# A change to a kernel

A Trainium2 kernel in raw Bass. Each change is traced through the code before it is run; then its result is given, and at the end why.

## The inputs

The reference program's inputs, by name, type and shape:

~~~text
x: float32 [16, 128, 128]
ctx_768: float32 [16, 128, 96]
L0_attn_Wq: float32 [128, 128]
L0_attn_bq: float32 [128]
L0_attn_Wk: float32 [128, 128]
L0_attn_bk: float32 [128]
L0_attn_Wv: float32 [128, 128]
L0_attn_bv: float32 [128]
L0_attn_Wo: float32 [128, 128]
L0_attn_bo: float32 [128]
L0_xattn_Wq: float32 [128, 512]
L0_xattn_Wk: float32 [96, 512]
L0_xattn_Wv: float32 [96, 512]
L0_xattn_Wo: float32 [512, 128]
L0_xattn_bo: float32 [128]
L0_ffn_Wg: float32 [16, 128]
L0_ffn_We_gate: float32 [16, 64, 128]
L0_ffn_We_up: float32 [16, 64, 128]
L0_ffn_We_down: float32 [16, 128, 64]
L0_ffn_Ws_gate: float32 [256, 128]
L0_ffn_Ws_up: float32 [256, 128]
L0_ffn_Ws_down: float32 [128, 256]
L0_ffn_Wsg: float32 [1, 128]
L1_attn_W_K: float32 [16, 64, 128]
L1_attn_W_Q: float32 [16, 64, 128]
L1_attn_W_V: float32 [16, 64, 128]
L1_attn_W_O: float32 [128, 1024]
L1_xattn_Wq: float32 [128, 128]
L1_xattn_Wk: float32 [128, 96]
L1_xattn_Wv: float32 [128, 96]
L1_xattn_Wo: float32 [128, 128]
L1_ffn_centroids: float32 [8, 128]
L1_ffn_W1: float32 [8, 128, 512]
L1_ffn_b1: float32 [8, 512]
L1_ffn_W2: float32 [8, 512, 128]
L1_ffn_b2: float32 [8, 128]
~~~

## The kernel

This version passes the check below. Parts that the changes do not touch are left out, as marked.

~~~python
from contextlib import ExitStack
import concourse.bass as bass
from concourse import mybir
F32 = mybir.dt.float32
BF16 = mybir.dt.bfloat16
F32R = mybir.dt.float32r
U32 = mybir.dt.uint32
ALU = mybir.AluOpType
ACT = mybir.ActivationFunctionType
AX = mybir.AxisListType
P = 128
NB = 16
CTX = 96
GB = 4
NG = NB // GB
EPS = 1e-5
NEG = -1e30
E0, E1 = 16, 8
NC0 = 10
G0 = E0 + 1
def wait(eng, sem, value):
    if isinstance(value, int) and value <= 0:
        return
    eng.wait_ge(sem, value)
# ... lines 25 to 29 left out
    def sem(self, name):
        self.phase_sems.append(self.nc.alloc_semaphore(name))
        return self.phase_sems[-1]
    def clear(self):
        for s in self.cleared:
            self.nc.release_semaphore(s)
        for s in self.phase_sems:
            self.nc.gpsimd.sem_clear(s)
        self.phase_sems, self.cleared = [], self.phase_sems
# ... lines 39 to 57 left out
def loop_groups(eng, body):
    body(0)
    with eng.Fori(1, NG) as g:
        body(g)
def attention(K, name, heads, hd, causal, wq, wk, wv, wo, bq=None, bk=None, bv=None, bo=None,
# ... lines 63 to 68 left out
    scale = float(hd) ** -0.5
# ... lines 70 to 76 left out
    with ExitStack() as ctx:
        def sb(n, shape, dt=F32):
            return ctx.enter_context(nc.sbuf_tensor(f"{name}_{n}", shape, dt))
        def sem(n):
            return K.sem(f"{name}_{n}")
        st, mv, ve, rs = sb("st", [P, 6]), sb("mv", [P, 2]), sb("ve", [P, 1]), sb("rs", [P, 1])
        carrier = sb("carrier", [P, 1])
        xn, xT = sb("xn", [P, P]), sb("xT", [P, 2, P])
        cb = sb("cb", [P, 2, P]) if cross else xT
        qT = sb("qT", [P, 2, nt, P])
# ... lines 87 to 90 left out
        pT = sb("pT", [P, 2, 4, P])
        oT = sb("oT", [P, nt, P])
        negmax, total, rtotal = sb("negmax", [P, 4, 4]), sb("total", [P, 4, 4]), sb("rtotal", [P, 4, 4])
        zeroed, stats, rooted = sem("zeroed"), sem("stats"), sem("rooted")
        normed, turned, x_turned = sem("normed"), sem("turned"), sem("x_turned")
        ctx_loaded = [sem("ctx_loaded0"), sem("ctx_loaded1")]
        q_made, k_made, v_made = sem("q_made"), sem("k_made"), sem("v_made")
        q_kept, k_kept, k_kept2, v_kept = sem("q_kept"), sem("k_kept"), sem("k_kept2"), sem("v_kept")
        scored, maxed, exped, inverted, scaled = (sem(n) for n in ("scored", "maxed", "exped", "inverted", "scaled"))
        p_turned, attended, o_kept, projected, added = (
            sem(n) for n in ("p_turned", "attended", "o_kept", "projected", "added"))
        p_kept = [sem("p_kept0"), sem("p_kept1")]
        block = ctx.enter_context(nc.Block())
# ... lines 104 to 218 left out
            def turn_p(b, j):
                wait(pe, scaled, quad(b, j) + 1)
                wait(pe, p_kept[j % 2], kept_p(b, j) - 1)
                for h in range(4):
                    mm = pe.transpose(tr[j % 2][:, h * P:(h + 1) * P], p[:, slot(b, j), h, :], K.ident[:, :])
                mm.then_inc(p_turned, 1)
# ... lines 225 to 330 left out
            def project(b):
                wait(dve, projected, b.n + 1)
                xb = K.x[:, seq(b.n), :].rearrange("p a d -> p (a d)")
                nc.vector.tensor_tensor(xb, bank_of("o")[:, 0:P], xb, ALU.add).then_inc(added, 1)
# ... lines 335 to 345 left out
            def score(b, j):
                if not j and not (b - 1).inside():
                    return
                b, j = (b, j - 1) if j else (b - 1, nq - 1)
                divide(b, j)
# ... lines 351 to 355 left out
            def turn_p(b, j):
                if isinstance(b.n, int) and b.n == NB - 1 and j == nq - 2:
                    divide(b, nq - 1)
# ... lines 359 to 364 left out
            def _(sp):
                for to, source, loaded in later:
                    sp.dma_start(to, source).then_inc(loaded, 16)
        if cross:
            @block.sync
            def _(sp):
                def make_k(b):
                    wait(sp, v_made, b.n - 1)
                    sp.dma_start(cb[:, b.par, :], ctxT[:, seq(b.n), :].rearrange("p a d -> p (a d)")).then_inc(ctx_loaded[b.par], 16)
                run(sp, make_k=make_k)
        @block.scalar
        def _(act):
# ... lines 377 to 390 left out
            def turn_p(b, j):
                if j % 2:
                    wait(act, p_turned, quad(b, j) + 1)
                    wait(act, attended, quad(b, j) - 1)
                    nc.scalar.activation(pT[:, 1, :, :].rearrange("p h q -> p (h q)"), tr[1][:, :],
                                         ACT.Copy).then_inc(p_kept[1], 1)
            def attend(b, j):
                if j < nq - 1:
                    return
                wait(act, attended, nq * (b.n + 1))
                wait(act, projected, b.n)
                for n in range(hb):
                    w = min(4, nt)
                    dst = oT[:, 4 * n:4 * n + w, :].rearrange("p t d -> p (t d)")
                    if small:
                        nc.scalar.activation(dst, ov[n][:, 0:w * P], ACT.Identity, bias=bv[:, 0:1]).then_inc(o_kept, 1)
                    else:
                        nc.scalar.activation(dst, ov[n][:, 0:w * P], ACT.Copy).then_inc(o_kept, 1)
            act.wait_ge(zeroed, 2)
            for s, n in weights:
# ... lines 411 to 420 stand in the diff
        def sem(s):
            return K.sem(f"{name}_{s}")
# ... lines 423 to 432 stand in the diff
            for s, c in weights:
                pe.wait_ge(s, c)
            for g in range(NG + 1):
# ... lines 436 to 486 stand in the diff
                    if wr is not None:
# ... lines 488 to 515 stand in the diff
        def sb(s, shape, dt=F32):
            return ctx.enter_context(nc.sbuf_tensor(f"{name}_{s}", shape, dt))
        def sem(s):
            return K.sem(f"{name}_{s}")
        e, prob = sb("e", [P, NB, E]), sb("prob", [P, NB, E])
        z, mx, tot = sb("z", [P, NB]), sb("mx", [P, NB]), sb("tot", [P, NB])
        top, idx, idxf = sb("top", [P, NB, 8]), sb("idx", [P, NB, 8], U32), sb("idxf", [P, NB, 8])
        hot0, hot1 = sb("hot0", [P, NB, E]), sb("hot1", [P, NB, E])
        G = E + 1 if shared else E
# ... lines 525 to 533 stand in the diff
        @block.scalar
        def _(act):
            if shared:
                act.wait_ge(shifted, 1)
                nc.scalar.activation(z[:, :], logits[:, :, E], ACT.Exp, scale=-1.0)
                nc.scalar.activation(prob[:, :, :], e[:, :, :], ACT.Exp).then_inc(exped, 1)
            else:
                nc.scalar.activation(e[:, :, :], logits[:, :, :], ACT.Exp, scale=-1.0).then_inc(exped, 1)
        @block.vector
        def _(dve):
            done = [0]
            def link(ins):
                done[0] += 1
                ins.then_inc(chain, 1)
                dve.wait_ge(chain, done[0])
# ... lines 549 to 573 left out
            last = nc.vector.tensor_tensor(gates[:, :, 0:E], hot0[:, :, :], over(mx[:, :]), ALU.mult)
            if shared:
                link(nc.vector.tensor_scalar(z[:, :], z[:, :], 1.0, None, ALU.add))
                last = nc.vector.reciprocal(gates[:, :, E], z[:, :])
            last.then_inc(routed, 1)
# ... lines 579 to 625 stand in the diff
    W = GB * P
    with ExitStack() as ctx:
        def sb(s, shape, dt=F32):
            return ctx.enter_context(nc.sbuf_tensor(f"{name}_{s}", shape, dt))
        def sem(s):
            return K.sem(f"{name}_{s}")
        silu, prod, hidden = sb("silu", [P, 2, W]), sb("prod", [P, 2, W]), sb("hidden", [P, 2, W])
        high, low = sb("high", [P, 2, W], F32R), sb("low", [P, 2, W], F32R)
        yT = sb("yT", [P, W])
        gated, raised, spread, silued, produced, weighed, parted_high, parted_low, multiplied = (
            sem(s) for s in ("gated", "raised", "spread", "silued", "produced", "weighed", "parted_high",
                             "parted_low", "multiplied"))
        y_kept, y_turned, added = sem("y_kept"), sem("y_turned"), sem("added")
        block = ctx.enter_context(nc.Block())
# ... lines 640 to 692 left out
        def _(dve):
            def add(g):
                wait(dve, y_turned, g + 1)
                xg = K.x[:, bass.ds(g * GB, GB), :]
                nc.vector.tensor_tensor(xg, out_ps[:, :].rearrange("p (i d) -> p i d", i=GB), xg, ALU.add).then_inc(added, 1)
            def group(g):
                for c in range(NC0):
# ... lines 700 to 711 left out
                    nc.vector.tensor_copy(high[:, c % 2, :], hidden[:, c % 2, :]).then_inc(parted_high, 1)
# ... lines 713 to 717 left out
        def _(pool):
            def group(g):
                for c in range(NC0):
                    before(pool, parted_high, g, c, 0)
                    before(pool, multiplied, g, c, 2)
# ... lines 723 to 729 stand in the diff
    up_ps, spread_ps, down_ps, out_ps = K.bank[0:4], K.bank[4:6], K.bank[6], K.bank[7]
    with ExitStack() as ctx:
        def sb(s, shape, dt=F32):
            return ctx.enter_context(nc.sbuf_tensor(f"{name}_{s}", shape, dt))
        def sem(s):
            return K.sem(f"{name}_{s}")
        geluT, hidden = sb("geluT", [P, 4, W]), sb("hidden", [P, 4, W])
        high, low = sb("high", [P, 4, W], F32R), sb("low", [P, 4, W], F32R)
        yT = sb("yT", [P, W])
        raised, gelued, spread, weighed, parted_high, parted_low, multiplied = (
            sem(s) for s in ("raised", "gelued", "spread", "weighed", "parted_high", "parted_low", "multiplied"))
        y_kept, y_turned, added = sem("y_kept"), sem("y_turned"), sem("added")
        block = ctx.enter_context(nc.Block())
        LAG = 3
        def before(eng, sem, g, c, k):
            wait(eng, sem, NT * g + c - k + 1)
        @block.tensor
        def _(pe):
            def up(g, c):
                e = c // 4
                before(pe, gelued, g, c, 4)
                part_matmul(pe, up_ps[c % 4][:, :], [w[:, c * P:(c + 1) * P] for w in w1],
                            [x[:, bass.ds(g * W, W)] for x in K.xsplit]).then_inc(raised, 1)
                if c % 4 == 0:
                    before(pe, weighed, g, c, 5)
                    pe.matmul(spread_ps[e % 2][:, :], sel[:, e * P:(e + 1) * P], gT[:, bass.ds(g * W, W)],
                              start=True, stop=True).then_inc(spread, 1)
            def down(g, c):
# ... lines 758 to 765 stand in the diff
                    mm = pe.transpose(out_ps[:, i * P:(i + 1) * P], yT[:, i * P:(i + 1) * P], K.ident[:, :])
                mm.then_inc(y_turned, 1)
            def group(g):
                for c in range(NT):
# ... lines 770 to 797 left out
            def add(g):
                wait(dve, y_turned, g + 1)
                xg = K.x[:, bass.ds(g * GB, GB), :]
                nc.vector.tensor_tensor(xg, out_ps[:, :].rearrange("p (i d) -> p i d", i=GB), xg, ALU.add).then_inc(added, 1)
# ... lines 802 to 808 left out
            def part(g, c):
                before(dve, weighed, g, c, 0)
                before(dve, multiplied, g, c, 4)
                nc.vector.tensor_copy(high[:, c % 4, :], hidden[:, c % 4, :]).then_inc(parted_high, 1)
# ... lines 813 to 821 left out
        def _(pool):
            def group(g):
                for c in range(NT):
                    before(pool, parted_high, g, c, 0)
                    before(pool, multiplied, g, c, 4)
                    nc.gpsimd.tensor_tensor(low[:, c % 4, :], hidden[:, c % 4, :], high[:, c % 4, :].bitcast(F32),
                                            ALU.subtract).then_inc(parted_low, 1)
            loop_groups(pool, group)
        @block.sync
        def _(sp):
            for g in range(NG):
                sp.wait_ge(added, g + 1)
# ... lines 834 to 960 stand in the diff
        def sb(n, shape, dt=F32):
            return ctx.enter_context(nc.sbuf_tensor(n, shape, dt))
        def sem(n):
            return ctx.enter_context(nc.semaphore(n))
        K.bank = [ctx.enter_context(nc.psum_tensor(f"bank{i}", [P, 512], F32)) for i in range(8)]
        K.x = sb("x_sb", [P, NB, P])
        K.ctxT = sb("ctxT_sb", [P, NB, P])
        K.ident, K.identb = sb("ident_sb", [P, P]), sb("identb", [P, P], BF16)
        mask, K.maskb = sb("mask_sb", [P, P]), sb("maskb", [P, 4, P], BF16)
        K.headmask, K.iota = sb("headmask_sb", [P, 16]), sb("iota_sb", [P, 16])
        K.ones, K.mean = sb("ones", [1, P]), sb("mean", [P, P])
        K.mhalf = sb("mhalf", [P, NB])
        K.xsplit = [sb("x_high", [P, NB * P], F32R), sb("x_low", [P, NB * P], F32R)]
        logits0, gates0 = sb("logits0", [P, NB, G0]), sb("gates0", [P, NB, G0])
# ... lines 975 to 980 stand in the diff
        w, loaded = {}, {}
        layer0 = ctx.enter_context(ExitStack())
        with nc.Block() as block:
            groups = {"self0": ["a_w", "a_b", "a_bo"], "cross0": ["c_wq", "c_wkv", "c_wo", "c_bo"],
                      "ffn0": ["f_wr", "f_wgu", "f_wd", "f_sel"], "self1": ["s_wqkv", "s_wo"],
                      "cross1": ["t_wqo", "t_wkv"], "ffn1": ["m_wr", "m_w1", "m_b1", "m_w2", "m_b2", "m_sel"]}
            for gname in ("self1", "cross1", "ffn1", "self0", "cross0", "ffn0"):
                loaded[gname] = (sem(f"loaded_{gname}"), 16 * len(groups[gname]))
                for n in groups[gname] if gname != "ffn1" else ():
                    scope = ctx if gname in ("self1", "cross1") else layer0
                    w[n] = scope.enter_context(nc.sbuf_tensor(f"{n}_sb", list(A[n].shape), F32))
            @block.sync
            def _(sp):
                for g in range(NG):
                    sp.dma_start(K.x[:, GB * g:GB * (g + 1), :],
                                 A["x"][GB * g:GB * (g + 1), :, :].rearrange("b t d -> t b d")).then_inc(K.x_loaded[g], 16)
            @block.scalar
            def _(act):
                for n, t in (("ident", K.ident), ("mask", mask), ("headmask", K.headmask), ("iota", K.iota)):
                    act.dma_start(t[:, :], A[n]).then_inc(consts_loaded, 16)
                for n in groups["self0"]:
                    act.dma_start(w[n][:, :], A[n]).then_inc(loaded["self0"][0], 16)
# ... lines 1003 to 1014 left out
        tiles = lambda t, n: t[:, :].rearrange("p (t d) -> p t d", t=n)
# ... lines 1016 to 1027 left out
                def part(n, width):
                    return [parts.enter_context(nc.sbuf_tensor(f"{n}_{k}", [P, width], F32R)) for k in ("high", "low")]
# ... lines 1030 to 1041 left out
            w[n] = sb(f"{n}_sb", list(A[n].shape))
        later = [(w[n][:, :], A[n], loaded["ffn1"][0]) for n in groups["ffn1"]]
        if phases > 3:
            s = w["s_wqkv"]
            attention(K, "self1", 16, 64, True, s[:, 0:1024], s[:, 1024:2048], s[:, 2048:3072],
# ... lines 1047 to 1074 stand in the diff
                    for gname, (q, n) in loaded.items():
                        if gname != "ffn1" or phases > 3:
                            sp.wait_ge(q, n)
                    sp.dma_start(out.rearrange("b t d -> t b d"), K.x[:, :, :]).then_inc(stored, 16)
                    sp.wait_ge(stored, 16)
def layout(inputs):
    import numpy as np
    I = {k: np.asarray(v) for k, v in inputs.items()}
# ... lines 1083 to 1086 left out
    L = {"x": I["x"], "ctxT": pad(I["ctx_768"].transpose(2, 0, 1))}
# ... lines 1088 to 1098 left out
    L["s_wqkv"] = np.concatenate([I["L1_attn_" + n].reshape(-1, P) for n in ("W_Q", "W_K", "W_V")], 0).T
    L["s_wo"] = rows(I["L1_attn_W_O"].T)
    L["t_wqo"] = np.concatenate([I["L1_xattn_Wq"].T, I["L1_xattn_Wo"].T], 1)
    L["t_wkv"] = pad(np.concatenate([I["L1_xattn_Wk"].T, I["L1_xattn_Wv"].T], 1))
    L["m_wr"] = I["L1_ffn_centroids"].T
# ... lines 1104 to 1110 stand in the diff
    L["headmask"] = (i[:, None] // 8 == np.arange(16)[None, :]).astype(np.float32)
    L["iota"] = np.tile(np.arange(16, dtype=np.float32), (P, 1))
    part_row = i[:, None] % 32 + np.where(i[:, None] < 96, 0, P)
    L["f_sel"] = (np.minimum(np.arange(NC0 * P) // 64, E0)[None, :] == part_row).astype(np.float32)
# ... lines 1115 to 1128 left out
~~~

## The check

Each version is built for the chip and then run in the instruction-level simulator with its race detector on. The run must end, and the outputs must be finite and agree with the reference within bounds. A version can fail by a data race, a semaphore race, a deadlock, NaN or inf, wrong values, a read of memory that it has not written, or a refusal by the build. The simulator fills memory that was never written with NaN and refuses most reads of bytes that still belong to an earlier tile.

## Change 1, to the kernel above

~~~diff
--- before.py
+++ after.py
@@ -411,10 +411,15 @@
                 act.wait_ge(s, n)
             run(act, score=score, attend=attend, **({} if small else {"make_k": make_k}),
                 **({"turn_p": turn_p} if p_on_act else {}))
-def normalise(K, name, xT=None, split=None, logits=None, wr=None, n=0, weights=(), weights_split=(), casts=()):
+def pieces(weights_split, g):
+    for tensors in weights_split:
+        n = tensors[0].shape[-1] // NG
+        yield [t[:, g * n:(g + 1) * n] for t in tensors]
+def normalise(K, name, xT=None, split=None, logits=None, wr=None, n=0, weights=(), weights_split=(), casts=(),
+              thirds=None):
     nc = K.nc
     W = GB * P
-    turned_ps, logit_ps = K.bank[0:2], K.bank[2:4]
+    turned_ps, product_ps, logit_ps = K.bank[0:2], K.bank[2:4], K.bank[4:6]
     with ExitStack() as ctx:
         def sb(s, shape, dt=F32):
             return ctx.enter_context(nc.sbuf_tensor(f"{name}_{s}", shape, dt))
@@ -423,10 +428,13 @@
         st, mv = sb("st", [P, NB, 6]), sb("mv", [P, NB, 2])
         ve, rs, xn = sb("ve", [P, NB]), sb("rs", [P, NB]), sb("xn", [P, 2, GB, P])
         xg = sb("xg", [P, 2, W]) if split else None
+        product = sb("product", [n, 2, W]) if split else None
         stats, rooted = sem("stats"), sem("rooted")
         normed, turned, kept, parted_high, parted_low = (
             sem(s) for s in ("normed", "turned", "kept", "parted_high", "parted_low"))
-        multiplied, saved, weights_high = sem("multiplied"), sem("saved"), sem("weights_high")
+        multiplied, product_kept, product_turned, saved = (
+            sem(s) for s in ("multiplied", "product_kept", "product_turned", "saved"))
+        weights_high, third = sem("weights_high"), sem("third")
         block = ctx.enter_context(nc.Block())
         @block.tensor
         def _(pe):
@@ -436,51 +444,59 @@
                 if g < NG:
                     pe.wait_ge(normed, g + 1)
                     wait(pe, kept, g - 1)
+                    if split:
+                        wait(pe, parted_high, g - 1)
                     for i in range(GB):
                         mm = pe.transpose(turned_ps[g % 2][:, i * P:(i + 1) * P], xn[:, g % 2, i, :], K.ident[:, :])
                     mm.then_inc(turned, 1)
                 if wr is not None and g:
                     pe.wait_ge(kept, g)
+                    wait(pe, product_kept, g - 2)
+                    pe.matmul(product_ps[(g - 1) % 2][0:n, :], wr, xg[:, (g - 1) % 2, :],
+                              start=True, stop=True).then_inc(multiplied, 1)
+                    pe.wait_ge(product_kept, g)
                     wait(pe, saved, g - 2)
                     for i in range(GB):
-                        mm = pe.matmul(logit_ps[(g - 1) % 2][:, 32 * i:32 * i + n],
-                                       xg[:, (g - 1) % 2, i * P:(i + 1) * P], wr, start=True, stop=True)
-                    mm.then_inc(multiplied, 1)
+                        mm = pe.transpose(logit_ps[(g - 1) % 2][:, 32 * i:32 * i + n],
+                                          product[:, (g - 1) % 2, i * P:(i + 1) * P], K.ident[0:n, 0:n])
+                    mm.then_inc(product_turned, 1)
         @block.vector
         def _(dve):
-            for b in range(NB):
-                last = nc.vector.bn_stats(st[:, b, :], K.x[:, b, :])
-            last.then_inc(stats, 1)
-            dve.wait_ge(stats, 1)
-            for b in range(NB):
-                last = nc.vector.bn_aggr(mv[:, b, :], st[:, b, :])
-            last.then_inc(stats, 1)
-            dve.wait_ge(stats, 2)
-            nc.vector.tensor_scalar(ve[:, :], mv[:, :, 1], EPS, None, ALU.add).then_inc(stats, 1)
-            for s, c in weights:
-                dve.wait_ge(s, c)
-            for w, high, _ in weights_split:
-                nc.vector.tensor_copy(high, w).then_inc(weights_high, 1)
-            dve.wait_ge(rooted, 1)
+            for k, group in enumerate((range(GB), range(GB, NB))):
+                cols = slice(group[0], group[-1] + 1)
+                for b in group:
+                    last = nc.vector.bn_stats(st[:, b, :], K.x[:, b, :])
+                last.then_inc(stats, 1)
+                dve.wait_ge(stats, 3 * k + 1)
+                for b in group:
+                    last = nc.vector.bn_aggr(mv[:, b, :], st[:, b, :])
+                last.then_inc(stats, 1)
+                dve.wait_ge(stats, 3 * k + 2)
+                nc.vector.tensor_scalar(ve[:, cols], mv[:, cols, 1], EPS, None, ALU.add).then_inc(stats, 1)
             for g in range(NG + 1):
                 if g < NG:
+                    dve.wait_ge(rooted, 1 if g == 0 else 2)
                     wait(dve, turned, g - 1)
                     for i in range(GB):
                         b = GB * g + i
                         last = nc.vector.tensor_scalar(xn[:, g % 2, i, :], K.x[:, b, :], mv[:, b, 0:1],
                                                        rs[:, b:b + 1], ALU.subtract, ALU.mult)
                     last.then_inc(normed, 1)
-                if split and g:
-                    dve.wait_ge(kept, g)
-                    nc.vector.tensor_copy(split[0][:, (g - 1) * W:g * W], xg[:, (g - 1) % 2, :]).then_inc(parted_high, 1)
                 if wr is not None and g:
                     dve.wait_ge(multiplied, g)
+                    wait(dve, product_turned, g - 2)
+                    nc.vector.tensor_copy(product[:, (g - 1) % 2, :], product_ps[(g - 1) % 2][0:n, :]).then_inc(product_kept, 1)
+                    dve.wait_ge(product_turned, g)
                     nc.vector.tensor_copy(
                         logits[:, GB * (g - 1):GB * g, :],
                         logit_ps[(g - 1) % 2][:, 0:P].rearrange("p (i e) -> p i e", i=GB)[:, :, 0:n]).then_inc(saved, 1)
         @block.scalar
         def _(act):
+            for s, c in weights:
+                act.wait_ge(s, c)
             for g in range(NG):
+                for w, high, _ in pieces(weights_split, g):
+                    nc.scalar.activation(high, w, ACT.Copy).then_inc(weights_high, 1)
                 act.wait_ge(turned, g + 1)
                 if split:
                     wait(act, parted_low, g - 1)
@@ -488,28 +504,47 @@
                         wait(act, multiplied, g - 1)
                 to = xg[:, g % 2, :] if split else xT[:, g * W:(g + 1) * W]
                 nc.scalar.activation(to, turned_ps[g % 2][:, :], ACT.Copy).then_inc(kept, 1)
+                if split:
+                    nc.scalar.activation(split[0][:, g * W:(g + 1) * W], turned_ps[g % 2][:, :],
+                                         ACT.Copy).then_inc(parted_high, 1)
+            for to, source in casts:
+                nc.scalar.activation(to, source, ACT.Copy)
         @block.gpsimd
         def _(pool):
-            pool.wait_ge(stats, 3)
-            nc.gpsimd.tensor_tensor(rs[:, :], ve[:, :], K.mhalf[:, :], ALU.pow).then_inc(rooted, 1)
+            for k, cols in enumerate((slice(0, GB), slice(GB, NB))):
+                pool.wait_ge(stats, 3 * k + 3)
+                nc.gpsimd.tensor_tensor(rs[:, cols], ve[:, cols], K.mhalf[:, cols], ALU.pow).then_inc(rooted, 1)
             for s, c in weights:
                 pool.wait_ge(s, c)
-            for to, fr in casts:
-                nc.gpsimd.tensor_copy(to, fr)
-            if split:
-                for g in range(NG):
+            count = 0
+            for g in range(NG):
+                for w, high, low in pieces(weights_split, g):
+                    count += 1
+                    pool.wait_ge(weights_high, count)
+                    nc.gpsimd.tensor_tensor(low, w, high.bitcast(F32), ALU.subtract)
+                if split:
                     pool.wait_ge(parted_high, g + 1)
                     cols = slice(g * W, (g + 1) * W)
                     nc.gpsimd.tensor_tensor(split[1][:, cols], xg[:, g % 2, :], split[0][:, cols].bitcast(F32),
                                             ALU.subtract).then_inc(parted_low, 1)
-            for i, (w, high, low) in enumerate(weights_split):
-                pool.wait_ge(weights_high, i + 1)
-                nc.gpsimd.tensor_tensor(low, w, high.bitcast(F32), ALU.subtract)
+            if thirds:
+                done = [0]
+                def link(ins):
+                    done[0] += 1
+                    ins.then_inc(third, 1)
+                    pool.wait_ge(third, done[0])
+                part_in_three(nc.gpsimd, link, *thirds)
+def part_in_three(eng, link, x, rest, parts):
+    link(eng.tensor_copy(parts[0], x))
+    link(eng.tensor_tensor(rest, x, parts[0], ALU.subtract))
+    link(eng.tensor_copy(parts[1], rest))
+    link(eng.tensor_tensor(rest, rest, parts[1], ALU.subtract))
+    link(eng.tensor_copy(parts[2], rest))
 def part_matmul(pe, out, a, b, start=True, stop=True):
     pe.matmul(out, a[0], b[0], start=start, stop=False)
     pe.matmul(out, a[0], b[1], start=False, stop=False)
     return pe.matmul(out, a[1], b[0], start=False, stop=stop)
-def route(K, name, logits, gates, experts, shared, gT, b2=None, weights=()):
+def route(K, name, logits, gates, experts, shared, gT):
     nc = K.nc
     E = experts
     with ExitStack() as ctx:
@@ -525,9 +560,8 @@
         parts, rest = sb("parts", [P, NB, P], BF16), sb("rest", [P, NB, G])
         turned_ps = [b[:, :].bitcast(BF16)[:, 0:GB * P] for b in K.bank[0:2]]
         chain, shifted, exped, routed = sem("chain"), sem("shifted"), sem("exped"), sem("routed")
-        zeroed, parted, turned, kept = sem("zeroed"), sem("parted"), sem("turned"), sem("kept")
-        turned_whole, kept_whole, biased, added = sem("turned_whole"), sem("kept_whole"), sem("biased"), sem("added")
-        gTf = sb("gTf", [E, GB * P]) if b2 is not None else None
+        zeroed, turned, kept = sem("zeroed"), sem("turned"), sem("kept")
+        CHAIN = 16 if shared else 13
         block = ctx.enter_context(nc.Block())
         def over(t):
             return t.unsqueeze(2).to_broadcast([P, NB, E])
@@ -579,47 +613,22 @@
             g3 = [parts[:, :, k * 32:k * 32 + G] for k in range(3)]
             dve.wait_ge(zeroed, 1)
             dve.wait_ge(routed, 1)
-            link(nc.vector.tensor_copy(g3[0], gates[:, :, :]))
-            link(nc.vector.tensor_tensor(rest[:, :, :], gates[:, :, :], g3[0], ALU.subtract))
-            link(nc.vector.tensor_copy(g3[1], rest[:, :, :]))
-            link(nc.vector.tensor_tensor(rest[:, :, :], rest[:, :, :], g3[1], ALU.subtract))
-            nc.vector.tensor_copy(g3[2], rest[:, :, :]).then_inc(parted, 1)
+            part_in_three(nc.vector, link, gates[:, :, :], rest[:, :, :], g3)
+            assert done[0] == CHAIN, done
             for g in range(NG):
                 dve.wait_ge(turned, g + 1)
                 nc.vector.tensor_copy(gT[:, g * GB * P:(g + 1) * GB * P], turned_ps[g % 2][:, :]).then_inc(kept, 1)
-            if b2 is not None:
-                for g in range(NG):
-                    dve.wait_ge(turned_whole, g + 1)
-                    wait(dve, biased, g)
-                    nc.vector.tensor_copy(gTf[:, :], K.bank[2 + g % 2][0:E, :]).then_inc(kept_whole, 1)
-                    dve.wait_ge(biased, g + 1)
-                    xg = K.x[:, GB * g:GB * g + GB, :].rearrange("p i d -> p (i d)")
-                    nc.vector.tensor_tensor(xg, K.bank[4 + g % 2][:, :], xg, ALU.add).then_inc(added, 1)
         @block.gpsimd
         def _(pool):
             nc.gpsimd.memset(parts[:, :, :], 0.0).then_inc(zeroed, 1)
         @block.tensor
         def _(pe):
-            for s, c in weights:
-                pe.wait_ge(s, c)
-            pe.wait_ge(parted, 1)
+            pe.wait_ge(chain, CHAIN)
             for g in range(NG):
                 wait(pe, kept, g - 1)
                 for i in range(GB):
                     mm = pe.transpose(turned_ps[g % 2][:, i * P:(i + 1) * P], parts[:, GB * g + i, :], K.identb[:, :])
                 mm.then_inc(turned, 1)
-            if b2 is not None:
-                for g in range(NG):
-                    wait(pe, kept_whole, g - 1)
-                    for i in range(GB):
-                        mm = pe.transpose(K.bank[2 + g % 2][0:E, i * P:(i + 1) * P], gates[:, GB * g + i, :], K.ident[:, :])
-                    mm.then_inc(turned_whole, 1)
-                    pe.wait_ge(kept_whole, g + 1)
-                    wait(pe, added, g - 1)
-                    for i in range(GB):
-                        mm = pe.matmul(K.bank[4 + g % 2][:, i * P:(i + 1) * P], gTf[:, i * P:(i + 1) * P], b2,
-                                       start=True, stop=True)
-                    mm.then_inc(biased, 1)
 def shared_mixture(K, name, gT, w_gate, w_up, w_down, sel):
     nc = K.nc
     gate_ps, up_ps, spread_ps, down_ps, out_ps = K.bank[0:2], K.bank[2:4], K.bank[4:6], K.bank[6], K.bank[7]
@@ -723,7 +732,7 @@
                     nc.gpsimd.tensor_tensor(low[:, c % 2, :], hidden[:, c % 2, :], high[:, c % 2, :].bitcast(F32),
                                             ALU.subtract).then_inc(parted_low, 1)
             loop_groups(pool, group)
-def mixture(K, name, gT, w1, b1, w2, sel, out, stored):
+def mixture(K, name, gT, w1, b1, w2, b2, sel, out, stored):
     nc = K.nc
     W = GB * P
     NT = 32
@@ -758,8 +767,11 @@
                 before(pe, parted_low, g, c, 0)
                 if c == 0:
                     wait(pe, y_kept, g)
+                    for k in range(3):
+                        pe.matmul(down_ps[:, :], b2[:, k * P:(k + 1) * P], gT[:, bass.ds(g * W, W)],
+                                  start=k == 0, stop=False)
                 part_matmul(pe, down_ps[:, :], [w[:, c, :] for w in w2], [high[:, c % 4, :], low[:, c % 4, :]],
-                            start=c == 0, stop=c == NT - 1).then_inc(multiplied, 1)
+                            start=False, stop=c == NT - 1).then_inc(multiplied, 1)
             def turn(g):
                 wait(pe, y_kept, g + 1)
                 for i in range(GB):
@@ -834,127 +846,191 @@
                 sp.dma_start(out[GB * g:GB * (g + 1), :, :].rearrange("b t d -> t b d"),
                              K.x[:, GB * g:GB * (g + 1), :]).then_inc(stored, 16)
             sp.wait_ge(stored, 16 * NG)
-def standardised_attention(K, name, xT, wq, wk, wv, wo, weights=()):
+def standardised_attention(K, name, xT, wq, wk, wv, wo, weights=(), weights_split=()):
     nc = K.nc
     W = GB * P
+    q_ps, k_ps, v_ps, score_ps = K.bank[0], K.bank[1], K.bank[2], K.bank[3:5]
+    spread_ps, turned_ps, attended_ps = K.bank[5], K.bank[6], K.bank[7]
+    out_ps = turned_ps
     with ExitStack() as ctx:
         def sb(s, shape, dt=F32):
             return ctx.enter_context(nc.sbuf_tensor(f"{name}_{s}", shape, dt))
         def sem(s):
             return K.sem(f"{name}_{s}")
-        cg = sb("cg", [P, W])
-        qT, kT, v = sb("qT", [P, W]), sb("kT", [P, W]), sb("v", [P, W])
+        qT, kT, v = sb("qT", [P, W]), sb("kT", [P, W]), sb("v", [P, 2, W])
+        p, pT, oT = sb("p", [P, 2, W]), sb("pT", [P, W]), sb("oT", [P, W])
         st, mv, means, dev, vp = (sb("st", [P, GB, 6]), sb("mv", [P, GB, 2]), sb("means", [P, GB]),
                                   sb("dev", [P, GB]), sb("vp", [P, GB]))
-        ve, rs, negmax, shift, tot, rtot = (sb(s, [P, GB]) for s in ("ve", "rs", "negmax", "shift", "tot", "rtot"))
-        p, pT, oT = sb("p", [P, W]), sb("pT", [P, W]), sb("oT", [P, W])
-        copied, made, kept, scored, spread = sem("copied"), sem("made"), sem("kept"), sem("scored"), sem("spread")
-        chain, rooted, exped, turned, attended, projected = (
-            sem(s) for s in ("chain", "rooted", "exped", "turned", "attended", "projected"))
-        okept = sem("okept")
+        ve, rs, negmax, shift, tot, rtot = (sb(s, [P, 2, GB]) for s in ("ve", "rs", "negmax", "shift", "tot", "rtot"))
+        q_made, k_made, v_made, q_kept, k_kept, v_kept = (
+            sem(s) for s in ("q_made", "k_made", "v_made", "q_kept", "k_kept", "v_kept"))
+        scored, averaged, mean_spread, deviated, var_spread, varied, rooted, shifted = (
+            sem(s) for s in ("scored", "averaged", "mean_spread", "deviated", "var_spread", "varied", "rooted",
+                             "shifted"))
+        exped, scaled, turned, p_kept, attended, o_kept, projected, added = (
+            sem(s) for s in ("exped", "scaled", "turned", "p_kept", "attended", "o_kept", "projected", "added"))
+        chain, weights_high = sem("chain"), sem("weights_high")
         block = ctx.enter_context(nc.Block())
-        CH = 16
         def part(t, i):
-            return t[:, i * P:(i + 1) * P]
-        @block.gpsimd
-        def _(pool):
-            def group(g):
-                wait(pool, made, 3 * g)
-                nc.gpsimd.tensor_copy(cg[:, :], K.ctxT[:, bass.ds(g * GB, GB), :].rearrange("p i t -> p (i t)")).then_inc(copied, 1)
-                wait(pool, chain, CH * g + 8)
-                nc.gpsimd.tensor_tensor(rs[:, :], ve[:, :], K.mhalf[:, 0:GB], ALU.pow).then_inc(rooted, 1)
-            loop_groups(pool, group)
+            return t[..., i * P:(i + 1) * P]
         @block.tensor
         def _(pe):
+            def project_in(g):
+                cols = slice(g * W, (g + 1) * W)
+                context = K.ctxT[:, GB * g:GB * (g + 1), :]
+                wait(pe, q_kept, g)
+                pe.matmul(q_ps[:, :], wq, xT[:, cols], start=True, stop=True).then_inc(q_made, 1)
+                wait(pe, k_kept, g)
+                pe.matmul(k_ps[:, :], wk, context.rearrange("p i t -> p (i t)"), start=True, stop=True).then_inc(k_made, 1)
+                wait(pe, v_kept, g)
+                for i in range(GB):
+                    mm = pe.matmul(part(v_ps, i), context[:, i, :], wv, start=True, stop=True)
+                mm.then_inc(v_made, 1)
+            def score(g):
+                pe.wait_ge(q_kept, g + 1)
+                pe.wait_ge(k_kept, g + 1)
+                wait(pe, exped, g - 1)
+                for i in range(GB):
+                    mm = pe.matmul(part(score_ps[g % 2], i), part(qT, i), part(kT, i), start=True, stop=True)
+                mm.then_inc(scored, 1)
+            def spread_mean(g):
+                pe.wait_ge(averaged, g + 1)
+                pe.matmul(spread_ps[:, 0:GB], K.mean[:, :], means[:, :], start=True, stop=True).then_inc(mean_spread, 1)
+            def spread_var(g):
+                pe.wait_ge(deviated, g + 1)
+                pe.matmul(spread_ps[:, 8:8 + GB], K.mean[:, :], vp[:, :], start=True, stop=True).then_inc(var_spread, 1)
+            def turn_p(g):
+                pe.wait_ge(scaled, g + 1)
+                wait(pe, added, g)
+                for i in range(GB):
+                    mm = pe.transpose(part(turned_ps, i), part(p[:, g % 2, :], i), K.ident[:, :])
+                mm.then_inc(turned, 1)
+            def attend(g):
+                pe.wait_ge(p_kept, g + 1)
+                wait(pe, o_kept, g)
+                for i in range(GB):
+                    mm = pe.matmul(part(attended_ps, i), part(v[:, g % 2, :], i), part(pT, i), start=True, stop=True)
+                mm.then_inc(attended, 1)
+            def project(g):
+                pe.wait_ge(o_kept, g + 1)
+                for i in range(GB):
+                    mm = pe.matmul(part(out_ps, i), part(oT, i), wo, start=True, stop=True)
+                mm.then_inc(projected, 1)
             for s, c in weights:
                 pe.wait_ge(s, c)
-            def group(g):
-                wait(pe, copied, g + 1)
-                wait(pe, chain, CH * g)
-                pe.matmul(K.bank[0][:, :], wq, xT[:, bass.ds(g * W, W)], start=True, stop=True).then_inc(made, 1)
-                pe.matmul(K.bank[1][:, :], wk, cg[:, :], start=True, stop=True).then_inc(made, 1)
-                for i in range(GB):
-                    mm = pe.matmul(part(K.bank[2], i), part(cg, i), wv, start=True, stop=True)
-                mm.then_inc(made, 1)
-                wait(pe, kept, 2 * g + 2)
-                for i in range(GB):
-                    mm = pe.matmul(part(K.bank[3], i), part(qT, i), part(kT, i), start=True, stop=True)
-                mm.then_inc(scored, 1)
-                wait(pe, chain, CH * g + 4)
-                pe.matmul(K.bank[4][:, 0:GB], K.mean[:, :], means[:, :], start=True, stop=True).then_inc(spread, 1)
-                wait(pe, chain, CH * g + 7)
-                pe.matmul(K.bank[4][:, 8:8 + GB], K.mean[:, :], vp[:, :], start=True, stop=True).then_inc(spread, 1)
-                wait(pe, chain, CH * g + 12)
-                for i in range(GB):
-                    mm = pe.transpose(part(K.bank[5], i), part(p, i), K.ident[:, :])
-                mm.then_inc(turned, 1)
-                wait(pe, chain, CH * g + 13)
-                for i in range(GB):
-                    mm = pe.matmul(part(K.bank[6], i), part(v, i), part(pT, i), start=True, stop=True)
-                mm.then_inc(attended, 1)
-                wait(pe, okept, g + 1)
-                for i in range(GB):
-                    mm = pe.matmul(part(K.bank[7], i), part(oT, i), wo, start=True, stop=True)
-                mm.then_inc(projected, 1)
-            loop_groups(pe, group)
+            for g in range(NG + 1):
+                if g < NG:
+                    project_in(g)
+                    score(g)
+                if g:
+                    turn_p(g - 1)
+                    attend(g - 1)
+                if g < NG:
+                    spread_mean(g)
+                if g:
+                    project(g - 1)
+                if g < NG:
+                    spread_var(g)
         @block.scalar
         def _(act):
-            def group(g):
-                wait(act, made, 3 * g + 1)
-                nc.scalar.activation(qT[:, :], K.bank[0][:, :], ACT.Copy).then_inc(kept, 1)
-                wait(act, made, 3 * g + 2)
-                nc.scalar.activation(kT[:, :], K.bank[1][:, :], ACT.Copy).then_inc(kept, 1)
-                wait(act, chain, CH * g + 10)
+            def exp(g):
+                act.wait_ge(shifted, g + 1)
+                wait(act, turned, g - 1)
                 for i in range(GB):
-                    e = nc.scalar.activation(part(p, i), part(K.bank[3], i), ACT.Exp, bias=shift[:, i:i + 1],
-                                             scale=rs[:, i:i + 1], accum_out=tot[:, i:i + 1])
+                    e = nc.scalar.activation(part(p[:, g % 2, :], i), part(score_ps[g % 2], i), ACT.Exp,
+                                             bias=shift[:, g % 2, i:i + 1], scale=rs[:, g % 2, i:i + 1],
+                                             accum_out=tot[:, g % 2, i:i + 1])
                 e.then_inc(exped, 1)
-                wait(act, attended, g + 1)
-                nc.scalar.activation(oT[:, :], K.bank[6][:, :], ACT.Copy).then_inc(okept, 1)
-            loop_groups(act, group)
+            def keep_in(g):
+                act.wait_ge(q_made, g + 1)
+                wait(act, scored, g)
+                nc.scalar.activation(qT[:, :], q_ps[:, :], ACT.Copy).then_inc(q_kept, 1)
+                act.wait_ge(k_made, g + 1)
+                nc.scalar.activation(kT[:, :], k_ps[:, :], ACT.Copy).then_inc(k_kept, 1)
+            def keep_p(g):
+                act.wait_ge(turned, g + 1)
+                wait(act, attended, g)
+                nc.scalar.activation(pT[:, :], turned_ps[:, :], ACT.Copy).then_inc(p_kept, 1)
+            def keep_o(g):
+                act.wait_ge(attended, g + 1)
+                wait(act, projected, g)
+                nc.scalar.activation(oT[:, :], attended_ps[:, :], ACT.Copy).then_inc(o_kept, 1)
+            for g in range(NG + 1):
+                if g:
+                    exp(g - 1)
+                if g < NG:
+                    keep_in(g)
+                if g:
+                    keep_p(g - 1)
+                    keep_o(g - 1)
+                if g < NG:
+                    for w, high, _ in pieces(weights_split, g):
+                        nc.scalar.activation(high, w, ACT.Copy).then_inc(weights_high, 1)
         @block.vector
         def _(dve):
-            def group(g):
-                step = [0]
-                def link(ins):
-                    step[0] += 1
-                    ins.then_inc(chain, 1)
-                    wait(dve, chain, CH * g + step[0])
-                wait(dve, made, 3 * g + 3)
-                link(nc.vector.tensor_copy(v[:, :], K.bank[2][:, :]))
-                wait(dve, scored, g + 1)
+            done = [0]
+            def link(ins):
+                done[0] += 1
+                ins.then_inc(chain, 1)
+                dve.wait_ge(chain, done[0])
+            def keep_v(g):
+                dve.wait_ge(v_made, g + 1)
+                wait(dve, attended, g - 1)
+                nc.vector.tensor_copy(v[:, g % 2, :], v_ps[:, :]).then_inc(v_kept, 1)
+            def scale(g):
+                dve.wait_ge(exped, g + 1)
+                link(nc.vector.reciprocal(rtot[:, g % 2, :], tot[:, g % 2, :]))
+                p4 = p[:, g % 2, :].rearrange("p (i k) -> p i k", i=GB)
+                nc.vector.tensor_tensor(p4, p4, rtot[:, g % 2, :].unsqueeze(2).to_broadcast([P, GB, P]),
+                                        ALU.mult).then_inc(scaled, 1)
+            def average(g):
+                dve.wait_ge(scored, g + 1)
                 for i in range(GB):
-                    last = nc.vector.bn_stats(st[:, i, :], part(K.bank[3], i))
+                    last = nc.vector.bn_stats(st[:, i, :], part(score_ps[g % 2], i))
                 link(last)
-                nc.vector.memset(dev[:, :], 0.0)
                 for i in range(GB):
                     last = nc.vector.bn_aggr(mv[:, i, :], st[:, i, :])
                 link(last)
-                link(nc.vector.tensor_copy(means[:, :], mv[:, :, 0]))
-                wait(dve, spread, 2 * g + 1)
-                link(nc.vector.tensor_tensor(dev[:, :], means[:, :], K.bank[4][:, 0:GB], ALU.subtract))
+                wait(dve, mean_spread, g)
+                nc.vector.tensor_copy(means[:, :], mv[:, :, 0]).then_inc(averaged, 1)
+                nc.vector.tensor_reduce(negmax[:, g % 2, :], score_ps[g % 2][:, :].rearrange("p (i k) -> p i k", i=GB),
+                                        AX.X, ALU.max, negate=True)
+            def deviate(g):
+                dve.wait_ge(mean_spread, g + 1)
+                dve.wait_ge(averaged, g + 1)
+                link(nc.vector.tensor_tensor(dev[:, :], means[:, :], spread_ps[:, 0:GB], ALU.subtract))
                 link(nc.vector.tensor_tensor(dev[:, :], dev[:, :], dev[:, :], ALU.mult))
-                link(nc.vector.tensor_tensor(vp[:, :], dev[:, :], mv[:, :, 1], ALU.add))
-                wait(dve, spread, 2 * g + 2)
-                link(nc.vector.tensor_scalar(ve[:, :], K.bank[4][:, 8:8 + GB], EPS, None, ALU.add))
-                link(nc.vector.tensor_reduce(negmax[:, :], K.bank[3][:, :].rearrange("p (i k) -> p i k", i=GB),
-                                             AX.X, ALU.max, negate=True))
-                wait(dve, rooted, g + 1)
-                link(nc.vector.tensor_tensor(shift[:, :], negmax[:, :], rs[:, :], ALU.mult))
-                wait(dve, exped, g + 1)
-                link(nc.vector.reciprocal(rtot[:, :], tot[:, :]))
-                p4 = p[:, :].rearrange("p (i k) -> p i k", i=GB)
-                link(nc.vector.tensor_tensor(p4, p4, rtot[:, :].unsqueeze(2).to_broadcast([P, GB, P]), ALU.mult))
-                wait(dve, turned, g + 1)
-                link(nc.vector.tensor_copy(pT[:, :], K.bank[5][:, :]))
-                wait(dve, projected, g + 1)
-                xg = K.x[:, bass.ds(g * GB, GB), :]
-                link(nc.vector.tensor_tensor(xg, K.bank[7][:, :].rearrange("p (i d) -> p i d", i=GB), xg, ALU.add))
-                last = nc.vector.memset(dev[:, 0:1], 0.0)
-                link(last)
-                link(nc.vector.memset(dev[:, 1:2], 0.0))
-                assert step[0] == CH
-            loop_groups(dve, group)
+                nc.vector.tensor_tensor(vp[:, :], dev[:, :], mv[:, :, 1], ALU.add).then_inc(deviated, 1)
+            def add(g):
+                dve.wait_ge(projected, g + 1)
+                xg = K.x[:, GB * g:GB * (g + 1), :]
+                nc.vector.tensor_tensor(xg, out_ps[:, :].rearrange("p (i d) -> p i d", i=GB), xg, ALU.add).then_inc(added, 1)
+            def find_shift(g):
+                dve.wait_ge(var_spread, g + 1)
+                nc.vector.tensor_scalar(ve[:, g % 2, :], spread_ps[:, 8:8 + GB], EPS, None, ALU.add).then_inc(varied, 1)
+                dve.wait_ge(rooted, g + 1)
+                nc.vector.tensor_tensor(shift[:, g % 2, :], negmax[:, g % 2, :], rs[:, g % 2, :], ALU.mult).then_inc(shifted, 1)
+            for g in range(NG + 1):
+                if g < NG:
+                    keep_v(g)
+                if g:
+                    scale(g - 1)
+                if g < NG:
+                    average(g)
+                    deviate(g)
+                    find_shift(g)
+                if g:
+                    add(g - 1)
+        @block.gpsimd
+        def _(pool):
+            count = 0
+            for g in range(NG):
+                pool.wait_ge(varied, g + 1)
+                nc.gpsimd.tensor_tensor(rs[:, g % 2, :], ve[:, g % 2, :], K.mhalf[:, 0:GB], ALU.pow).then_inc(rooted, 1)
+                for w, high, low in pieces(weights_split, g):
+                    count += 1
+                    pool.wait_ge(weights_high, count)
+                    nc.gpsimd.tensor_tensor(low, w, high.bitcast(F32), ALU.subtract)
 def decoder(nc, A, out, phases=7):
     K = Shared(nc)
     with ExitStack() as ctx:
@@ -975,6 +1051,7 @@
         logits1, gates1 = sb("logits1", [P, NB, E1]), sb("gates1", [P, NB, E1])
         gT = sb("gT", [P, NB * P], BF16)
         sel0, sel1 = sb("sel0", [P, NC0 * P], BF16), sb("sel1", [P, E1 * P], BF16)
+        b2, b2_rest = sb("b2", [P, 3 * P], BF16), sb("b2_rest", [P, P])
         K.x_loaded = [sem(f"x_loaded{g}") for g in range(NG)]
         consts_loaded, consts_made = sem("consts_loaded"), sem("consts_made")
         stored = sem("stored")
@@ -1047,28 +1124,30 @@
                       tiles(w["s_wo"], 8), weights=[loaded["self1"]], later=later)
             K.clear()
         if phases > 4:
-            with nc.sbuf_tensor("xT_sb", [P, NB * P], F32) as xT:
-                normalise(K, "norm_cross1", xT)
-                K.clear()
-                t, r = w["t_wqo"], w["t_wkv"]
-                standardised_attention(K, "cross1", xT, t[:, 0:P], r[:, 0:P], r[:, P:2 * P], t[:, P:2 * P],
-                                       weights=[loaded["cross1"]])
-                K.clear()
-        if phases > 5:
-            with ExitStack() as parts:
+            with ExitStack() as scope:
                 def part(n, width):
-                    return [parts.enter_context(nc.sbuf_tensor(f"{n}_{k}", [P, width], F32R)) for k in ("high", "low")]
+                    return [scope.enter_context(nc.sbuf_tensor(f"{n}_{k}", [P, width], F32R)) for k in ("high", "low")]
                 w1, w2 = part("m_w1", 4 * E1 * P), part("m_w2", 4 * E1 * P)
-                normalise(K, "norm_ffn1", None, K.xsplit, logits1, w["m_wr"][:, :], E1, weights=[loaded["ffn1"]],
-                          casts=[(sel1[:, :], w["m_sel"][:, :])],
-                          weights_split=[(w["m_w1"][:, :], w1[0][:, :], w1[1][:, :]),
-                                         (w["m_w2"][:, :], w2[0][:, :], w2[1][:, :])])
-                K.clear()
-                route(K, "route1", logits1, gates1, E1, False, gT, b2=w["m_b2"][:, :], weights=[loaded["ffn1"]])
-                K.clear()
-                mixture(K, "ffn1", gT, w1, w["m_b1"], [tiles(t, 32) for t in w2], sel1, out, stored)
-                K.clear()
-        else:
+                with nc.sbuf_tensor("xT_sb", [P, NB * P], F32) as xT:
+                    normalise(K, "norm_cross1", xT, weights=[loaded["ffn1"]],
+                              weights_split=[(w["m_w1"][:, :], w1[0][:, :], w1[1][:, :])])
+                    K.clear()
+                    t, r = w["t_wqo"], w["t_wkv"]
+                    standardised_attention(K, "cross1", xT, t[:, 0:P], r[:, 0:P], r[:, P:2 * P], t[:, P:2 * P],
+                                           weights=[loaded["cross1"]],
+                                           weights_split=[(w["m_w2"][:, :], w2[0][:, :], w2[1][:, :])])
+                    K.clear()
+                if phases > 5:
+                    third = lambda t: [t[:, k * P:(k + 1) * P] for k in range(3)]
+                    normalise(K, "norm_ffn1", None, K.xsplit, logits1, w["m_wr"][:, :], E1, weights=[loaded["ffn1"]],
+                              casts=[(sel1[:, :], w["m_sel"][:, :])],
+                              thirds=(w["m_b2"][:, :], b2_rest[:, :], third(b2)))
+                    K.clear()
+                    route(K, "route1", logits1, gates1, E1, False, gT)
+                    K.clear()
+                    mixture(K, "ffn1", gT, w1, w["m_b1"], [tiles(t, 32) for t in w2], b2, sel1, out, stored)
+                    K.clear()
+        if phases < 6:
             with nc.Block() as block:
                 @block.sync
                 def _(sp):
@@ -1104,7 +1183,9 @@
     L["m_w1"] = I["L1_ffn_W1"].transpose(1, 0, 2).reshape(P, -1)
     L["m_b1"] = I["L1_ffn_b1"].reshape(-1, P).T
     L["m_w2"] = rows(I["L1_ffn_W2"].reshape(-1, P))
-    L["m_b2"] = I["L1_ffn_b2"]
+    L["m_b2"] = np.zeros((P, P), np.float32)
+    for r in (0, 32, 64):
+        L["m_b2"][r:r + E1] = I["L1_ffn_b2"]
     i = np.arange(P)
     L["ident"] = np.eye(P, dtype=np.float32)
     L["mask"] = np.where(i[None, :] <= i[:, None], 0.0, NEG).astype(np.float32)
~~~

### Trace

1. Hunks in order.
- `pieces` is new: it cuts each weight tensor into NG=4 column slices.
- `normalise`: `product_ps` takes banks 2-3 and `logit_ps` moves to banks 4-5. New are `product` [n,2,W] and semaphores `product_kept`, `product_turned`, `third`. Statistics run in two parts. The high split, weight highs and casts move to ACT; the low pieces and `thirds` go to Pool.
- `part_in_three` is new. `route` loses `b2`/`weights` and `parted`; PE waits `chain` at CHAIN 16 or 13.
- `mixture`: three b2 matmuls open the `down_ps` group (bank 6).
- `standardised_attention` is rewritten as a pipeline: banks 0,1,2 for q,k,v; 3-4 scores; 5 spreads; 6 turned and out; 7 attended.
- `decoder`: new `b2`, `b2_rest`; `w1`, `w2` parts are allocated earlier. `layout`: `m_b2` becomes [128,128] with copies at rows 0, 32, 64.

2. `pieces`. m_w1 and m_w2 have 4096 columns, so each slice is 1024 and four slices cover everything. ACT issues one `weights_high` increment per piece; Pool waits `count` 1..4. ACT and Pool both wait `loaded["ffn1"]` (16*6=96) in norm_cross1. In cross1 neither waits again, but that phase follows the block in which both did.

3. Statistics. For k=0, `stats` reaches 1, 2, 3; for k=1, 4, 5, 6. DVE waits 3k+1 and 3k+2; Pool waits 3 and 6. `ve[:, cols]` is 0:4 then 4:16, matching `rs`. DVE reads `rs` columns 0:4 after `rooted` 1 and the rest after 2. No early column is read.

4. Are `xg` and `turned_ps` reused too early? ACT at g=2 overwrites `xg[:,0]` after `parted_low` 1 and `multiplied` 1. Its readers are Pool for group 0 and the single matmul for group 0, and both are covered. DVE no longer reads it. PE at g=2 overwrites bank 0 after `kept` 1 and `parted_high` 1, so both ACT reads have ended. Pool's read of `split[0]` and `xg` follows `parted_high`, attached to the later ACT instruction; ACT is strict FIFO per the Trainium skill's TensorE page.

5. Product path at g=1: `multiplied` 1, DVE copies bank 2 partitions 0:n into `product[:,0]`, `product_kept` 1, PE transposes, `product_turned` 1, DVE reads bank 4. At g=3 PE reuses bank 2 after `product_kept` 1, already passed, and bank 4 after `saved` 1. DVE rewrites `product[:,0]` after `product_turned` 1. At g=4 only the second half runs. DVE issues `normed` for g before waiting `multiplied` g, and PE needs `normed` g+1 first, so there is no cycle.
Shapes: stationary wr [128,n], moving [128,512], output [n,512], one bank. Transpose input is [n,128], identity [n,n], output [128,n] fp32. The read takes only columns 32i..32i+n, all written. n is 8 here; for the first layer 17 fits under 32. That call is left out, as are its weight shapes.

6. Casts and thirds. ACT waits the weights before casting `m_sel`. Pool waits them before reading `m_b2`. Each dependent Pool step is linked by `third`. Operands are SBUF only, so Pool can access them. `b2` columns 0:128, 128:256, 256:384 are all written before mixture.

7. Route. `part_in_three` gives five links where four links and one `parted` stood. The assertion against 16 or 13 depends on links in lines left out, so it cannot be counted here. If it holds, PE's wait on `chain` covers all parts, and `zeroed` is ordered through DVE.

8. b2 in mixture. gT row 32k+e holds gate part k; `m_b2` has the bias on those rows and zero elsewhere, also on 96-127, where `parts` was zeroed by the memset. The three matmuls give (sum of b2 parts)^T times (sum of gate parts), output [d, tokens], the same orientation as `w2`. `start=k == 0` clears bank 6's `has_written` bits after `y_kept` g; the later matmuls use start=False; stop comes at c=31. One group is open in the bank. The PSUM sums are fp32. The bias reaches x through yT exactly once, and the removed route addition does not double it.

9. Attention, PE against ACT and DVE, first trip. PE: q, k, v, then `score(0)` after `q_kept`, `k_kept` 1. DVE: keep_v(0), average(0), `averaged` 1; PE `mean_spread` 1; `deviated` 1; `var_spread` 1; `varied` 1; Pool `rooted` 1; `shifted` 1. Nothing waits ahead of its producer.
Middle trip g=1: ACT exp(0) needs `shifted` 1, then keep_in(1); PE score(1); DVE scale(0) gives `scaled` 1; PE turn_p(0); ACT keep_p(0); attend(0); keep_o(0). DVE average(1) runs before PE's spread_mean(1). project(0) needs only ACT, then spread_var(1) frees find_shift(1), then add(0). Last trip g=4: exp(3), scale(3), turn_p(3) after `added` 3, issued in trip 3; attend, project, add(3). No deadlock.

10. Does bank 6 collide in its two roles? turn_p(g) waits `added` g, the end of the previous DVE read. project(g) waits `o_kept` g+1; keep_o(g) follows keep_p(g) on ACT, so the `turned_ps` read is over. Bank 7: attend(g) waits `o_kept` g. Banks 3-4: score(2) waits `exped` 1, and exp(0) followed `shifted` 1, which lies behind DVE's reads. Bank 5: spread_mean(g+1) follows `averaged` g+2, which DVE issues after `ve` of g was read (it waits `rooted`). spread_var(g) follows `deviated`, after the mean was read.

11. SBUF slots. `v[:, g%2]` rewrite waits `attended` g-1; its first read is behind `scaled`, itself after keep_v in DVE order. `p` rewrite waits `turned` g-1. `qT`/`kT` wait `scored` g; `pT` waits `attended` g; `oT` waits `projected` g. Pool rewrites `rs[:, g%2]` after `varied` g+1; DVE had waited `exped` g in scale(g-1), so exp(g-2) has ended; the same covers `shift`. ACT rewrites `tot[:, g%2]` in exp(g) after `shifted` g+1, which DVE issues after its reciprocal in scale(g-2). `means` waits `mean_spread` g; `vp` is behind `var_spread` g.
Same-engine reads: `negmax` has no increment, but dev's two links follow it before `shift` reads it. `rtot` and `dev` are linked.

12. Space in the largest phase, mixture: constants and shared 49,472 bytes, persistent weights 55,968, parts 65,536, mixture buffers 34,816, total 205,792 against about 212,800. That leaves about 7 KiB. Cross1 holds 170,976 + 8,192 + about 17,000, less than that.

13. Weighing. No data race, cycle or unwritten read appears. Residual doubts are CHAIN, counted in unseen lines, the first-layer calls, and the `t[..., ...]` index in `part`. The riskiest new access is PE's project into bank 6 over `turned_ps`, closed by `pe.wait_ge(o_kept, g + 1)` together with `wait(pe, added, g)`. The forecast is a pass.

Verdict before the run: it passes the check (chance of passing: 77 in 100).

### Result

The version passed the check.

## Why change 1 passed

A near version deadlocked:

~~~text
DeadlockException: Deadlock detected!
simulate(): machine quiescent with 15 timeline(s) still parked — deadlock:
  The program has branches, so an instruction said to be still to come may never run.
  Core 0: PE is stuck at I-5166 (Matmult, kernel.py:442): norm_cross1_parted_high (Sem229) is 0 and must be >= 1. Nothing found on this core adds to it.
  Core 0: PL is stuck at I-5273 (EventSemaphore, just before kernel.py:37): barrier_Pool_Activation_PE_DVE_SP_gather (Sem96) is 2 and must be >= 4. SP I-5663 (Drain) would add 1, but comes 1 instruction after I-5271, where SP is stuck; 17 more instructions would add to it.
[cut]
~~~

From that version to this one (the hunks that bear on the fault; 10 others are left out):

~~~diff
--- before.py
+++ after.py
@@ -438,5 +445,6 @@
                     pe.wait_ge(normed, g + 1)
                     wait(pe, kept, g - 1)
-                    wait(pe, parted_high, g - 1)
+                    if split:
+                        wait(pe, parted_high, g - 1)
                     for i in range(GB):
                         mm = pe.transpose(turned_ps[g % 2][:, i * P:(i + 1) * P], xn[:, g % 2, i, :], K.ident[:, :])
~~~

The easiest break is a wait whose increment exists in only one configuration. `normalise` serves `norm_cross1` with `xT` and no `split`, and later `norm_ffn1` with `K.xsplit`. ACT adds to `parted_high` only under `if split:`. In `norm_cross1` it therefore stays 0, and only `kept` counts.

On PE, `wait(pe, parted_high, g - 1)` asks for -1 at g=0 and 0 at g=1; the helper skips both. At g=2 it asks for 1. The near version issued this wait unconditionally. Its message fits: PE stuck, `norm_cross1_parted_high` "is 0 and must be >= 1. Nothing found on this core adds to it". Pool at the block's gather barrier is a consequence. In the passing version the line stands under `if split:`, so a PE wait exists exactly where ACT increments.

Dropping the wait in `norm_cross1` leaves no hazard. `turned_ps[g % 2]` then has one ACT reader, and `wait(pe, kept, g - 1)` covers it. With `split`, the same bank is read twice, and both waits stand.

The deciding rule comes from the code: a wait needs a reachable increment. The message confirms it for this semaphore. The other orders the trace closed, such as bank 6 through `o_kept` and `added`, rest on the code and on this simulator pass; no chip run is shown.

The trace in hindsight. The forecast was right. Recounted: 49,472 + 55,968 + 65,536 + 34,816 = 205,792 bytes, which leaves about 7,000. The forecast rested on steps 9 to 11, which ran the attention pipeline. Step 4 quoted "`kept` 1 and `parted_high` 1" for the `split` case only. It never ran `norm_cross1`, where `parted_high` stays 0, so the place where the near version hung was not closed. Step 7 left CHAIN to unseen lines and step 5 left the first-layer call; the pass settles both, and the `t[..., ...]` index named in step 13.

To carry over. When a wait is added to a helper that is called with and without an option, run each call's counts and check that the increment is issued in every call that issues the wait; a wait for `g - 1` stays silent until g=2.
